# A change to a kernel

A Trainium2 kernel in Tile for eight cores. Each change is traced through the code before it is run; then its result is given, and at the end why.

## The inputs

From the reference program:

~~~python
kernel_name = 'mk_recurrent_d2_jaxref_r8_7eacc9'
~~~

The reference program's inputs, by name, type and shape, before any split over the cores:

~~~text
L0_attn_x: bfloat16 [4, 512, 128]
L0_attn_Wq: bfloat16 [128, 128]
L0_attn_Wk: bfloat16 [128, 128]
L0_attn_Wv: bfloat16 [128, 128]
L0_attn_Wo: bfloat16 [128, 128]
L0_attn_bo: bfloat16 [128]
L0_attn_wk_comp: bfloat16 [16]
L0_attn_wv_comp: bfloat16 [16]
L0_attn_pe: bfloat16 [16, 128]
L0_attn_Wg: bfloat16 [128, 3]
L0_attn_bg: bfloat16 [3]
L0_ffn_W1: bfloat16 [8, 128, 512]
L0_ffn_b1: bfloat16 [8, 512]
L0_ffn_W2: bfloat16 [8, 512, 128]
L0_ffn_b2: bfloat16 [8, 128]
L0_ffn_Wr: bfloat16 [128, 8]
L0_ffn_br: bfloat16 [8]
L1_attn_ln_w: bfloat16 [128]
L1_attn_ln_b: bfloat16 [128]
L1_attn_W_qkv: bfloat16 [128, 384]
L1_attn_b_qkv: bfloat16 [384]
L1_attn_W_proj: bfloat16 [128, 128]
L1_attn_b_proj: bfloat16 [128]
L1_ffn_gate_w: bfloat16 [128, 8]
L1_ffn_gate_b: bfloat16 [8]
L1_ffn_w1: bfloat16 [8, 128, 512]
L1_ffn_b1: bfloat16 [8, 512]
L1_ffn_w2: bfloat16 [8, 512, 128]
L1_ffn_b2: bfloat16 [8, 128]
~~~

## The kernel

This version passes the check below. Parts that the changes do not touch are left out, as marked.

~~~python
import functools
import ml_dtypes
import numpy as np
import concourse.bass as bass
import concourse.tile as tile
from concourse import mybir
from concourse.libnrt import (
    PhysicalAddress,
    get_dma_mask_from_physical,
    logical_to_physical_core_id,
)
F32 = mybir.dt.float32
BF = mybir.dt.bfloat16
U32 = mybir.dt.uint32
AF = mybir.ActivationFunctionType
ALU = mybir.AluOpType
AX = mybir.AxisListType
BIG = 1.0e30
SCALE = float(1.0 / np.sqrt(8.0))
EPS = 1e-5
# ... lines 21 to 27 left out
def _tables():
# ... lines 29 to 52 left out
    ident = np.eye(128, dtype=np.float32)
# ... lines 54 to 71 left out
    cneg = np.tile((-1e-30 * (np.arange(8) + 1))[None, :], (128, 1))
    iota8 = np.tile(np.arange(8)[None, :], (128, 1))
# ... lines 74 to 77 left out
def _ranks(arm):
    base = arm.logical - arm.logical % 8
    phys = [logical_to_physical_core_id(base + q, arm.node_id_4, trn_type="TRN2") for q in range(8)]
    return arm.logical % 8, phys
def _target(arm, rank):
    me, phys = _ranks(arm)
    pa = PhysicalAddress.from_phys(phys[rank], node_id=arm.node_id_4)
    return dict(
        pid=pa.pnc,
        routing_id=pa.rid,
        dma_engine_mask=get_dma_mask_from_physical(int(arm) % 128, phys[rank]),
    )
def kernel(tc, ins, outs):
    nc = tc.nc
    out = outs[0]
    v, sc, g, te = nc.vector, nc.scalar, nc.gpsimd, nc.tensor
# ... lines 94 to 105 left out
    with sb_cm as sb, ps_cm as psp, f_cm as fp, acc_cm as accp:
        cnt = [0]
        def T(shape, dt=BF, name=None):
            cnt[0] += 1
            return sb.tile(list(shape), dt, name=f"{name or 't'}_{cnt[0]}")
        def PS(shape, dt=F32):
            cnt[0] += 1
            return psp.tile(list(shape), dt, name=f"ps_{cnt[0]}", tag="ps")
        def PF(shape, dt=F32):
            cnt[0] += 1
            return fp.tile(list(shape), dt, name=f"pf_{cnt[0]}", tag="pf")
        def ACC(shape, dt=F32):
            cnt[0] += 1
            return accp.tile(list(shape), dt, name=f"acc_{cnt[0]}", tag="acc")
        def mm(o, l, r, start, stop, chk=False):
            return te.matmul(o, l, r, start=start, stop=stop, skip_group_check=not chk)
# ... lines 122 to 125 left out
        sc.dma_start(out=com[:], in_=t_com_a[:, :])
# ... lines 127 to 131 left out
        ident = com[:, 0:128]
# ... lines 133 to 145 left out
        cneg, iota8, kk16 = hf[:, 0:8], hf[:, 8:16], hf[:, 16:32]
        hm32, em32, id8, spos = hf[:, 32:36], hf[:, 36:40], hf[:, 40:48], hf[:, 48:56]
        sc.dma_start(out=W3[:, 256:384], in_=ins["L0_attn_Wv"][:, :])
        W1s, W2s = [], []
# ... lines 150 to 152 left out
        def load_w(L, n1, n2):
# ... lines 154 to 156 left out
            for hh in range(2):
                es = slice(4 * hh, 4 * hh + 4)
                nc.sync.dma_start(
                    out=W2s[L][:, es, :, :], in_=ins[n2][es, :, :].rearrange("e (p c) d -> p e c d", c=4)
# ... lines 161 to 165 left out
        rowb = T([128, 400], BF, "rowb")
        v.memset(rowb[:], 0.0)
        b1t = T([128, 8, 4], BF, "b1t")
        g.dma_start(out=wkv[0:16, 0:1], in_=ins["L0_attn_wk_comp"][:].unsqueeze(1))
        g.dma_start(out=wkv[0:16, 1:2], in_=ins["L0_attn_wv_comp"][:].unsqueeze(1))
        Wgr = T([128, 11], BF, "Wgr")
        g.dma_start(out=Wgr[:, 0:3], in_=ins["L0_attn_Wg"][:, :])
        g.dma_start(out=Wgr[:, 3:11], in_=ins["L0_ffn_Wr"][:, :])
        g.dma_start(out=rowb[0:1, 0:3], in_=ins["L0_attn_bg"][:].unsqueeze(0))
        g.dma_start(out=rowb[0:1, 3:11], in_=ins["L0_ffn_br"][:].unsqueeze(0))
        g.dma_start(out=pe[0:16, :], in_=ins["L0_attn_pe"][:, :])
        g.dma_start(out=b1t[:], in_=ins["L0_ffn_b1"].rearrange("e (p c) -> p e c", c=4))
# ... lines 178 to 184 left out
            in_=t_mask[bass.ds(half, 1), :, :].squeeze(0).rearrange("p (j k) -> p j k", j=8),
        )
        load_w(0, "L0_ffn_W1", "L0_ffn_W2")
        b2pad = T([128, 128], BF, "b2pad")
        g.memset(b2pad[:], 0.0)
        g.dma_start(out=b2pad[0:8, :], in_=ins["L0_ffn_b2"][:, :])
        g.dma_start(out=rowb[0:1, 16:144], in_=ins["L0_attn_bo"][:].unsqueeze(0))
        Wo = T([128, 128], BF, "Wo")
        nc.sync.dma_start(out=Wo[:], in_=ins["L0_attn_Wo"][:, :])
        xo = T([128, 2, 128], BF, "xo")
        nc.sync.dma_start(
            out=xo[:],
# ... lines 197 to 203 stand in the diff
        Wp = T([128, 128], BF, "Wp")
        nc.sync.dma_start(out=Wp[:], in_=ins["L1_attn_W_proj"][:, :])
        lnwb = T([128, 2], BF, "lnwb")
        g.dma_start(out=lnwb[:, 0:1], in_=ins["L1_attn_ln_w"][:].unsqueeze(1))
        g.dma_start(out=lnwb[:, 1:2], in_=ins["L1_attn_ln_b"][:].unsqueeze(1))
        bqk = T([128, 2], BF, "bqk")
        g.dma_start(out=bqk[:], in_=ins["L1_attn_b_qkv"][0:256].rearrange("(k p) -> p k", p=128))
        bv = T([1, 128], BF, "bv")
        g.dma_start(out=bv[:], in_=ins["L1_attn_b_qkv"][256:384].unsqueeze(0))
        gw = T([128, 8], BF, "gw")
        g.dma_start(out=gw[:], in_=ins["L1_ffn_gate_w"][:, :])
        gb = T([128, 8], BF, "gb")
        g.dma_start(out=gb[:], in_=ins["L1_ffn_gate_b"][:].partition_broadcast(128))
        b1o = T([128, 512], BF, "b1o")
        g.memset(b1o[:], 0.0)
        b2o = T([128, 128], BF, "b2o")
        g.memset(b2o[:], 0.0)
        g.dma_start(out=b1o[32:40, :], in_=ins["L1_ffn_b1"][:, :])
        g.dma_start(out=b2o[32:40, :], in_=ins["L1_ffn_b2"][:, :])
        g.dma_start(out=rowb[0:1, 144:272], in_=ins["L1_attn_b_proj"][:].unsqueeze(0))
        onerow = ident[:, 0:1].to_broadcast([128, 128])
        rwp = T([128, 2, 128], BF, "rwp")
        v.memset(rwp[:], 0.0)
# ... lines 227 to 236 left out
        negm0 = [T([128, 4, 32], BF, "negm0") for _ in range(2)]
        for t in range(2):
            v.memset(negm0[t][:], 0.0)
        V1 = T([128, 4, 16, 9], BF, "V1")
        g.memset(V1[:], 1.0)
        negm1 = T([128, 2, 4, 4, 32], BF, "negm1")
        g.memset(negm1[:], 0.0)
        wpad = T([128, 2, 128], BF, "wpad")
        g.memset(wpad[:], 0.0)
        every = [T([128, 7, 128], BF, "every") for _ in range(2)]
        for t in range(2):
            g.memset(every[t][:], 0.0)
        zoth = T([128, 256], BF, "zoth")
        cc_cm = tc.collective(
            replica_groups=GROUPS, shared_outs=[zoth[:], every[0][:], every[1][:]], sems=3
        )
        cc = cc_cm.__enter__()
        def rsqrt(var, rows, scale=1.0, bias=EPS, sgn=-0.5, name="rs"):
            l = T([128, rows], F32, name + "l")
            bt = T([128, 1], F32, name + "b")
            v.memset(bt[:], bias)
            sc.activation(l[:], var, AF.Ln, scale=scale, bias=bt[:])
            r = T([128, rows], F32, name)
            sc.activation(r[:], l[:], AF.Exp, scale=sgn)
            return r, l
# ... lines 262 to 290 left out
        for t in range(4):
            st6 = T([128, 6], F32, "st6")
            v.bn_stats(st6[:], xr[:, t, :])
            v.bn_aggr(mv[:, t, :], st6[:])
        rstd, _ = rsqrt(mv[:, :, 1], 4, name="rstd0")
        for t in range(4):
            v.tensor_scalar(xn[:, t, :], xr[:, t, :], mv[:, t, 0:1], rstd[:, t : t + 1], ALU.subtract, ALU.mult)
        xTp = PS([128, 512], BF)
        for t in range(4):
            te.transpose(xTp[:, 128 * t : 128 * t + 128], xn[:, t, :], ident)
        xnT = T([128, 512], BF, "xnT")
        v.tensor_copy(xnT[:, 256:512], xTp[:, bass.ds(half * 256, 256)])
        v.tensor_copy(xnT[:, 0:256], xTp[:, bass.ds((1 - half) * 256, 256)])
        Gp = PS([128, 4, 80])
        for t in range(4):
            mm(Gp[:, t, 0:72], xn[:, t, :], RT[:, t, :], True, True)
        Gq = PS([128, 8])
        for n_, t in enumerate(range(4)):
            mm(Gq[:], xn[:, t, :], trig[:, t, :], n_ == 0, n_ == 3)
        G = T([128, 8, 4, 8], BF, "G")
        sc.activation(
            G[:],
            Gp[:, :, 0:64].rearrange("p t (f b) -> p f t b", f=8),
            AF.Copy,
        )
        sc.activation(xcs[:, 64:96].rearrange("p (t b) -> p t b", t=4), Gp[:, :, 64:72], AF.Copy)
        Gqs = T([128, 8], BF, "Gqs")
        sc.activation(Gqs[:], Gq[:], AF.Copy)
        Up = PS([128, 4, 32])
        mm(Up[:], W3[:, 128:256], G[:, 0:4, :, :], True, False)
        mm(Up[:], W3s[:, 128:256], G[:, 4:8, :, :], False, True)
        Uq = PS([128, 4])
        mm(Uq[:], W3[:, 0:128], Gqs[:, 0:4], True, False)
        mm(Uq[:], W3s[:, 0:128], Gqs[:, 4:8], False, True)
        Um = T([128, 4, 32], F32, "Um")
        v.tensor_tensor(Um[:], Up[:], fm.unsqueeze(2).to_broadcast([128, 4, 32]), ALU.mult)
        Uqm = T([128, 4], F32, "Uqm")
        v.tensor_tensor(Uqm[:], Uq[:], fm, ALU.mult)
        ckf = T([128, 32], F32, "ckf")
        v.reduce_sum(ckf[:], Um[:].rearrange("p f n -> p n f"), axis=AX.X)
        qsum = T([128, 1], F32, "qsum")
        v.reduce_sum(qsum[:], Uqm[:], axis=AX.X)
        qsb = T([128, 1], BF, "qsb")
# ... lines 334 to 339 stand in the diff
        kp2 = PS([128, 512])
        mm(kp2[:], W3s[:, 128:256], xnT[:], True, True)
        kps = T([128, 2, 512], BF, "kps")
        sc.activation(kps[:, 0, :], kp[:], AF.Copy)
        sc.activation(kps[:, 1, :], kp2[:], AF.Copy)
        qp = PS([128, 2, 256])
        mm(qp[:, 0, :], W3[:, 0:128], xnT[:, 256:512], True, True)
        mm(qp[:, 1, :], W3s[:, 0:128], xnT[:, 256:512], True, True)
        q12 = T([128, 2, 256], BF, "q12")
        v.tensor_tensor(q12[:, 0, :], qp[:, 0, :], Ct[:, 256:512], ALU.mult)
        v.tensor_tensor(q12[:, 1, :], qp[:, 1, :], St[:, 256:512], ALU.mult)
        qT = T([128, 256], BF, "qT")
        v.tensor_tensor(qT[:], q12[:, 0, :], q12[:, 1, :], ALU.add)
        v.tensor_tensor(qk_s[:, 0, :], kps[:, 0, :], Ct, ALU.mult)
        v.tensor_tensor(qk_s[:, 1, :], kps[:, 1, :], St, ALU.mult)
        kT = T([128, 512], BF, "kT")
        v.tensor_tensor(kT[:], qk_s[:, 0, :], qk_s[:, 1, :], ALU.add)
# ... lines 357 to 360 left out
        for c in range(4):
            qv = qT[:].rearrange("p (j q) -> p j q", j=8)
            if c < 2:
                v.tensor_scalar(qbd[:, :, c, :], qv, hm32[:, c : c + 1], None, ALU.mult)
            else:
                sc.activation(qbd[:, :, c, :], qv, AF.Copy, scale=hm32[:, c : c + 1])
        sc.activation(kall[:, :, 64:96], kcs[:, 0:32].unsqueeze(1).to_broadcast([128, 8, 32]), AF.Copy)
        impp = PS([128, 32])
        mm(impp[:], qsb[:].to_broadcast([128, 128]), kcs[:, 0:32], True, True)
# ... lines 370 to 373 left out
        ix8 = T([128, 8], U32, "ix8")
        v.max_index(ix8[:], im8[:], imps[:])
        for i in range(2):
            idx = v.value_load(ix8[0:1, i : i + 1], min_val=0, max_val=31)
            col = (idx * 16 + (1 - half) * 256) % 512
            v.tensor_copy(
                kall[:, :, 96 + 8 * i : 104 + 8 * i],
                kT[:, bass.ds(col, 8)].unsqueeze(1).to_broadcast([128, 8, 8]),
            )
            v.tensor_copy(xcs[:, 96 + 8 * i : 104 + 8 * i], xnT[:, bass.ds(col, 8)])
# ... lines 384 to 386 left out
        v.scalar_tensor_tensor(
            pos[:],
            ixf[:].unsqueeze(2).to_broadcast([128, 2, 8]),
            16.0,
            kk16.rearrange("p (i k) -> p i k", i=2),
            ALU.mult,
            ALU.add,
        )
        v.tensor_tensor(
            msk2[:, :, 96:112],
            pos[:].rearrange("p i k -> p (i k)").unsqueeze(1).to_broadcast([128, 8, 16]),
            spos.unsqueeze(2).to_broadcast([128, 8, 16]),
            ALU.is_gt,
        )
        for hh in range(2):
            vp = PS([64, 4, 128])
            for k in range(4):
                j = 4 * hh + k
                mm(vp[:, k, :], xnT[:, 224 + 32 * j : 288 + 32 * j], W3[:, 256:384], True, True)
            sc.activation(
                Vw[:, 4 * hh : 4 * hh + 4, :, 0:8],
                vp[:].rearrange("p j (h d) -> p j h d", h=16),
                AF.Copy,
            )
        vcp = PS([128, 128])
        mm(vcp[:], xcs[:], W3[:, 256:384], True, False)
# ... lines 413 to 445 stand in the diff
        w1, w2 = W1s[0], W2s[0]
        w1v = w1[:].rearrange("p e (q c) -> p e q c", c=4)
        def ffn0_up(e):
            for c2 in range(2):
                hp = PF([128, 2, 256])
                for k in range(2):
                    c = 2 * c2 + k
                    mm(hp[:, k, :], w1v[:, e, :, c], xnT[:, 256:512], True, True)
                    sc.activation(hT[:, e, c, :], hp[:, k, :], AF.Relu, bias=b1f[:, e, c : c + 1])
        def ffn0_down(eh):
            for t in range(2):
                yp = PF([128, 4, 128])
                for k in range(4):
                    e = 4 * eh + k
                    for c in range(4):
                        mm(yp[:, k, :], hT[:, e, c, 128 * t : 128 * t + 128], w2[:, e, c, :], c == 0, c == 3)
                es = slice(4 * eh, 4 * eh + 4)
                v.tensor_tensor(
                    ys0[:, t, es, :],
                    yp[:],
                    rwp[:, t, es].unsqueeze(2).to_broadcast([128, 4, 128]),
                    ALU.mult,
                )
        def ffn0_sum():
            for t in range(2):
                mm(y0[:, t, :], rwT[:, 128 * t : 128 * t + 128], b2pad[:], t == 0, False)
            for t in range(2):
                for e in range(8):
                    mm(y0[:, t, :], ident, ys0[:, t, e, :], False, e == 7)
        gmx = T([128, 2], F32, "gmx")
        v.reduce_max(gmx[:], glg[:], axis=AX.X)
        v.tensor_tensor(glg[:], glg[:], gmx[:].unsqueeze(2).to_broadcast([128, 2, 3]), ALU.subtract)
        gex = T([128, 2, 3], F32, "gex")
        sc.activation(gex[:], glg[:], AF.Exp)
        gsm = T([128, 2], F32, "gsm")
        v.reduce_sum(gsm[:], gex[:], axis=AX.X)
        v.reciprocal(gsm[:], gsm[:])
        gat = T([128, 2, 3], F32, "gat")
        v.tensor_tensor(gat[:], gex[:], gsm[:].unsqueeze(2).to_broadcast([128, 2, 3]), ALU.mult)
        oT = T([128, 256], BF, "oT")
        PTs = []
        def l0_rows(t):
            R = T([128, 4, 4, 7], F32, "R")
            G4 = [slice(32 * i, 32 * i + 32) for i in range(4)]
            rps = [PS([128, 4, 112]) for _ in range(4)]
# ... lines 491 to 514 left out
            nTp = PS([128, 128], BF)
# ... lines 516 to 519 left out
        def l0_exp(t, nT):
            PT = T([112, 4, 4, 4, 32], BF, "PT")
            G4 = [slice(32 * i, 32 * i + 32) for i in range(4)]
            tps = [PS([112, 4, 128]) for _ in range(4)]
# ... lines 524 to 533 left out
            for i in range(4):
                sc.activation(
# ... lines 536 to 538 left out
                    scale=SCALE,
                )
            return PT
        def l0_pv(t, PT):
            ow = ACC([128, 16, 9])
            ocs = PS([128, 16, 18])
            for i in range(4):
                for c in range(4):
                    h = 4 * i + c
                    for k in range(4):
                        j = 4 * t + k
                        Q = slice(32 * k, 32 * k + 32)
                        te.matmul(
                            ow[Q, h, :], PT[0:64, i, k, c, :], Vw[:, j, h, :], start=True, stop=True,
                            skip_group_check=True, tile_position=(0, 32 * k),
                        )
                        te.matmul(
                            ocs[Q, h, :], PT[64:112, i, k, c, :], Vcs[64:112, h, :], start=True, stop=True,
                            skip_group_check=True, tile_position=(64, 32 * k),
                        )
            den = T([128, 3, 16], F32, "den")
            ocv = ocs[:].rearrange("p h (s k) -> p s h k", s=2)
            v.tensor_scalar(den[:, 0:2, :], ocv[:, :, :, 8], 1e-30, None, ALU.max)
            v.tensor_scalar(den[:, 2, :], ow[:, :, 8], 1e-30, None, ALU.max)
            v.reciprocal(den[:], den[:])
            v.tensor_tensor(
                den[:], den[:], gat[:, t, :].unsqueeze(2).to_broadcast([128, 3, 16]), ALU.mult
            )
            o3 = T([128, 3, 16, 8], BF, "o3")
            v.tensor_tensor(
                o3[:, 0:2], ocv[:, :, :, 0:8], den[:, 0:2].unsqueeze(3).to_broadcast([128, 2, 16, 8]), ALU.mult
            )
            v.tensor_tensor(
                o3[:, 2], ow[:, :, 0:8], den[:, 2].unsqueeze(2).to_broadcast([128, 16, 8]), ALU.mult
            )
            o01 = T([128, 128], BF, "o01")
            fl = o3[:].rearrange("p s h d -> p s (h d)")
            v.tensor_tensor(o01[:], fl[:, 0], fl[:, 1], ALU.add)
            v.tensor_tensor(o01[:], o01[:], fl[:, 2], ALU.add)
            oTp = PS([128, 128], BF)
            te.transpose(oTp[:], o01[:], ident)
            v.tensor_copy(oT[:, 128 * t : 128 * t + 128], oTp[:])
            s0 = PS([128, 128])
            mm(s0[:], oT[:, 128 * t : 128 * t + 128], Wo[:], True, False)
            mm(s0[:], onerow, rowb[:, 16:144], False, True)
            return s0
        def silu(src, name):
            e1 = T([128, 2, 128], F32, name + "e")
            yc = T([128, 2, 128], F32, name + "y")
            v.tensor_scalar(yc[:], src, -40.0, None, ALU.max)
            sc.activation(e1[:], yc[:], AF.Exp, scale=-1.0)
            sc.activation(e1[:], e1[:], AF.Ln, bias=1.0)
            sc.activation(e1[:], e1[:], AF.Exp, scale=-1.0)
            gt = T([128, 2, 128], F32, name + "g")
            v.tensor_tensor(gt[:], e1[:], src, ALU.mult)
            return gt
        nT0 = l0_rows(0)
# ... lines 596 to 640 stand in the diff
        g.tensor_scalar(Wl[:], Wqkv[:], lnw32[:], None, ALU.mult)
        bcp = PS([128, 2])
        for k in range(2):
            mm(bcp[:, k : k + 1], Wqkv[:, 128 * k : 128 * k + 128], lnwb[:, 1:2], True, True)
        bcol = T([128, 2], F32, "bcol")
        v.tensor_tensor(bcol[:], bcp[:], bqk[:], ALU.add)
        bqm = T([128, 4], F32, "bqm")
        v.tensor_scalar(bqm[:], hm32, bcol[:, 0:1], None, ALU.mult)
# ... lines 649 to 863 stand in the diff
        for t in range(2):
            nc.sync.dma_start(out=of[128 * t : 128 * t + 128, :], in_=res[t][:])
            nc.sync.dma_start(out=rest[:, :, t, :], in_=every[t][:])
~~~

## The check

Each version is built for the chip and then run in the instruction-level simulator with its race detector on. The run must end, and the outputs must be finite and agree with the reference within bounds. A version can fail by a data race, a semaphore race, a deadlock, NaN or inf, wrong values, a read of memory that it has not written, or a refusal by the build. The simulator fills memory that was never written with NaN and refuses most reads of bytes that still belong to an earlier tile. Tile gives a tile its slot at its first write; tiles of one tag take their slots in the order in which the code first writes them, while other ready work may be reordered; a deadlock over slots is found when the kernel is built.

## Change 1, to the kernel above

~~~diff
--- before.py
+++ after.py
@@ -197,7 +197,7 @@
             in_=x_in[0, bass.ds(half * 256, 256), :].rearrange("(t p) d -> p t d", p=128),
         )
         b1f = T([128, 8, 4], F32, "b1f")
-        v.tensor_copy(b1f[:], b1t[:])
+        g.tensor_copy(b1f[:], b1t[:])
         Wqkv = T([128, 384], BF, "Wqkv")
         nc.sync.dma_start(out=Wqkv[:], in_=ins["L1_attn_W_qkv"][:, :])
         load_w(1, "L1_ffn_w1", "L1_ffn_w2")
@@ -334,6 +334,33 @@
         v.tensor_copy(qsb[:], qsum[:])
         kcs = T([128, 48], BF, "kcs")
         v.tensor_scalar(kcs[:, 0:32], ckf[:], pecs[:], None, ALU.add)
+        lgp = PF([128, 2, 11])
+        for t in range(2):
+            mm(lgp[:, t, :], xnT[:, 256 + 128 * t : 384 + 128 * t], Wgr[:], True, False)
+            mm(lgp[:, t, :], onerow, rowb[:, 0:11], False, True)
+        sr = T([128, 2, 8], F32, "sr")
+        v.tensor_tensor(sr[:], lgp[:, :, 3:11], cneg.unsqueeze(1).to_broadcast([128, 2, 8]), ALU.max)
+        glg = T([128, 2, 3], F32, "glg")
+        v.tensor_copy(glg[:], lgp[:, :, 0:3])
+        m8 = T([128, 2, 8], F32, "m8")
+        for t in range(2):
+            v.max(m8[:, t, :], sr[:, t, :])
+        rmask = T([128, 2, 8], F32, "rmask")
+        v.tensor_tensor(rmask[:], sr[:], m8[:, :, 1:2].to_broadcast([128, 2, 8]), ALU.is_ge)
+        rd = T([128, 2, 8], F32, "rd")
+        v.tensor_tensor(rd[:], sr[:], m8[:, :, 0:1].to_broadcast([128, 2, 8]), ALU.subtract)
+        rex = T([128, 2, 8], F32, "rex")
+        sc.activation(rex[:], rd[:], AF.Exp)
+        v.tensor_tensor(rex[:], rex[:], rmask[:], ALU.mult)
+        rsum = T([128, 2], F32, "rsum")
+        v.reduce_sum(rsum[:], rex[:], axis=AX.X)
+        v.reciprocal(rsum[:], rsum[:])
+        v.tensor_tensor(rwp[:, :, 0:8], rex[:], rsum[:].unsqueeze(2).to_broadcast([128, 2, 8]), ALU.mult)
+        rwTp = PF([128, 256], BF)
+        for t in range(2):
+            te.transpose(rwTp[:, 128 * t : 128 * t + 128], rwp[:, t, :], ident)
+        rwT = T([128, 256], BF, "rwT")
+        v.tensor_copy(rwT[:], rwTp[:])
         qk_s = T([128, 2, 512], BF, "k12")
         kp = PS([128, 512])
         mm(kp[:], W3[:, 128:256], xnT[:], True, True)
@@ -413,33 +440,6 @@
         mm(vcp[:], wvp[:], pe[:], False, True)
         v.tensor_copy(Vcs[64:96, :, 0:8], vcp[64:96, :].rearrange("p (h d) -> p h d", h=16))
         v.tensor_copy(Vcs[96:112, :, 9:17], vcp[96:112, :].rearrange("p (h d) -> p h d", h=16))
-        lgp = PS([128, 2, 11])
-        for t in range(2):
-            mm(lgp[:, t, :], xnT[:, 256 + 128 * t : 384 + 128 * t], Wgr[:], True, False)
-            mm(lgp[:, t, :], onerow, rowb[:, 0:11], False, True)
-        sr = T([128, 2, 8], F32, "sr")
-        v.tensor_tensor(sr[:], lgp[:, :, 3:11], cneg.unsqueeze(1).to_broadcast([128, 2, 8]), ALU.max)
-        glg = T([128, 2, 3], F32, "glg")
-        v.tensor_copy(glg[:], lgp[:, :, 0:3])
-        m8 = T([128, 2, 8], F32, "m8")
-        for t in range(2):
-            v.max(m8[:, t, :], sr[:, t, :])
-        rmask = T([128, 2, 8], F32, "rmask")
-        v.tensor_tensor(rmask[:], sr[:], m8[:, :, 1:2].to_broadcast([128, 2, 8]), ALU.is_ge)
-        rd = T([128, 2, 8], F32, "rd")
-        v.tensor_tensor(rd[:], sr[:], m8[:, :, 0:1].to_broadcast([128, 2, 8]), ALU.subtract)
-        rex = T([128, 2, 8], F32, "rex")
-        sc.activation(rex[:], rd[:], AF.Exp)
-        v.tensor_tensor(rex[:], rex[:], rmask[:], ALU.mult)
-        rsum = T([128, 2], F32, "rsum")
-        v.reduce_sum(rsum[:], rex[:], axis=AX.X)
-        v.reciprocal(rsum[:], rsum[:])
-        v.tensor_tensor(rwp[:, :, 0:8], rex[:], rsum[:].unsqueeze(2).to_broadcast([128, 2, 8]), ALU.mult)
-        rwTp = PS([128, 256], BF)
-        for t in range(2):
-            te.transpose(rwTp[:, 128 * t : 128 * t + 128], rwp[:, t, :], ident)
-        rwT = T([128, 256], BF, "rwT")
-        v.tensor_copy(rwT[:], rwTp[:])
         y0 = ACC([128, 2, 128])
         hT = T([128, 8, 4, 256], BF, "hT0")
         ys0 = T([128, 2, 8, 128], BF, "ys0")
@@ -596,45 +596,6 @@
         nT1 = l0_rows(1)
         PT0 = l0_exp(0, nT0)
         PT1 = l0_exp(1, nT1)
-        s0s = [l0_pv(t, PT) for t, PT in ((0, PT0), (1, PT1))]
-        for e in range(8):
-            ffn0_up(e)
-            if e == 4:
-                ffn0_down(0)
-        ffn0_down(1)
-        ffn0_sum()
-        g0 = silu(y0[:], "g0")
-        x1 = T([128, 2, 128], F32, "x1")
-        for t in range(2):
-            tmp = T([128, 128], F32, "tmp")
-            v.tensor_tensor(tmp[:], g0[:, t, :], s0s[t][:], ALU.mult)
-            v.tensor_tensor(x1[:, t, :], tmp[:], xo[:, t, :], ALU.add)
-        mv1 = T([128, 2, 2], F32, "mv1")
-        for t in range(2):
-            st6 = T([128, 6], F32, "st6b")
-            v.bn_stats(st6[:], x1[:, t, :])
-            v.bn_aggr(mv1[:, t, :], st6[:])
-        rs, lrs = rsqrt(mv1[:, :, 1], 2, scale=1.0 + EPS, bias=EPS * EPS, name="rs1")
-        rstd1, _ = rsqrt(mv1[:, :, 1], 2, name="rstd1")
-        irs = T([128, 2], F32, "irs")
-        sc.activation(irs[:], lrs[:], AF.Exp, scale=0.5)
-        ir2 = T([128, 2], F32, "ir2")
-        v.tensor_tensor(ir2[:], irs[:], rstd1[:], ALU.mult)
-        zn = T([128, 2, 128], BF, "zn")
-        z = T([128, 2, 128], F32, "z")
-        for t in range(2):
-            v.tensor_scalar(zn[:, t, :], x1[:, t, :], mv1[:, t, 0:1], rs[:, t : t + 1], ALU.subtract, ALU.mult)
-        zTp = PS([128, 256], BF)
-        for t in range(2):
-            te.transpose(zTp[:, 128 * t : 128 * t + 128], zn[:, t, :], ident)
-        zT = T([128, 256], BF, "zT")
-        v.tensor_copy(zT[:], zTp[:])
-        for t in range(2):
-            v.tensor_scalar(z[:, t, :], x1[:, t, :], mv1[:, t, 0:1], rstd1[:, t : t + 1], ALU.subtract, ALU.mult)
-        for arm in tc.SwitchCoreId([mybir.EngineType.Pool], n=256):
-            me, _ = _ranks(arm)
-            cc.remote_dma(zoth[:], zT[:], remote_sem=cc.sems[0], **_target(arm, me ^ 1))
-            cc.wait_inc(cc.sems[0], 16, acquire=[zoth[:]])
         Wl = T([128, 384], BF, "Wl")
         lnw32 = T([128, 1], F32, "lnw32")
         g.tensor_copy(lnw32[:], lnwb[:, 0:1])
@@ -649,215 +610,329 @@
         bvp = PS([1, 128])
         mm(bvp[:], lnwb[:, 1:2], Wqkv[:, 256:384], True, True)
         v.tensor_tensor(rowb[0:1, 272:400], bvp[:], bv[:], ALU.add)
-        qp1 = PS([128, 256])
-        mm(qp1[:], Wl[:, 0:128], zT[:], True, True)
-        qb1 = T([128, 4, 256], BF, "qb1")
-        for c in range(4):
-            sc.activation(
-                qb1[:, c, :], qp1[:], AF.Identity, bias=bqm[:, c : c + 1], scale=hm32[:, c : c + 1]
+        s0s = [l0_pv(t, PT) for t, PT in ((0, PT0), (1, PT1))]
+        for e in range(8):
+            ffn0_up(e)
+            if e == 4:
+                ffn0_down(0)
+        ffn0_down(1)
+        ffn0_sum()
+        g0 = silu(y0[:], "g0")
+        x1 = T([128, 2, 128], F32, "x1")
+        for t in range(2):
+            tmp = T([128, 128], F32, "tmp")
+            v.tensor_tensor(tmp[:], g0[:, t, :], s0s[t][:], ALU.mult)
+            v.tensor_tensor(x1[:, t, :], tmp[:], xo[:, t, :], ALU.add)
+        def l1():
+            mv1 = T([128, 2, 2], F32, "mv1")
+            for t in range(2):
+                st6 = T([128, 6], F32, "st6b")
+                v.bn_stats(st6[:], x1[:, t, :])
+                v.bn_aggr(mv1[:, t, :], st6[:])
+            rs, lrs = rsqrt(mv1[:, :, 1], 2, scale=1.0 + EPS, bias=EPS * EPS, name="rs1")
+            rstd1, _ = rsqrt(mv1[:, :, 1], 2, name="rstd1")
+            irs = T([128, 2], F32, "irs")
+            sc.activation(irs[:], lrs[:], AF.Exp, scale=0.5)
+            ir2 = T([128, 2], F32, "ir2")
+            v.tensor_tensor(ir2[:], irs[:], rstd1[:], ALU.mult)
+            zn = T([128, 2, 128], BF, "zn")
+            z = T([128, 2, 128], F32, "z")
+            for t in range(2):
+                v.tensor_scalar(zn[:, t, :], x1[:, t, :], mv1[:, t, 0:1], rs[:, t : t + 1], ALU.subtract, ALU.mult)
+            zTp = PS([128, 256], BF)
+            for t in range(2):
+                te.transpose(zTp[:, 128 * t : 128 * t + 128], zn[:, t, :], ident)
+            zT = T([128, 256], BF, "zT")
+            v.tensor_copy(zT[:], zTp[:])
+            for t in range(2):
+                g.tensor_scalar(z[:, t, :], x1[:, t, :], mv1[:, t, 0:1], rstd1[:, t : t + 1], ALU.subtract, ALU.mult)
+            for arm in tc.SwitchCoreId([mybir.EngineType.Pool], n=256):
+                me, _ = _ranks(arm)
+                cc.remote_dma(zoth[:], zT[:], remote_sem=cc.sems[0], **_target(arm, me ^ 1))
+                cc.wait_inc(cc.sems[0], 16, acquire=[zoth[:]])
+            lp = PS([128, 2, 8])
+            for t in range(2):
+                mm(lp[:, t, :], zT[:, 128 * t : 128 * t + 128], gw[:], True, True)
+            qp1 = PS([128, 256])
+            mm(qp1[:], Wl[:, 0:128], zT[:], True, True)
+            qb1 = T([128, 4, 256], BF, "qb1")
+            def qmask(c):
+                sc.activation(
+                    qb1[:, c, :], qp1[:], AF.Identity, bias=bqm[:, c : c + 1], scale=hm32[:, c : c + 1]
+                )
+            k1 = T([128, 512], BF, "k1")
+            k1x = T([128, 4, 512], BF, "k1x")
+            def kproj(src, o):
+                kp_ = PS([128, 256])
+                mm(kp_[:], Wl[:, 128:256], src, True, True)
+                sc.activation(k1[:, 256 * o : 256 * o + 256], kp_[:], AF.Identity, bias=bcol[:, 1:2])
+                ks = slice(256 * o, 256 * o + 256)
+                for c in range(4):
+                    g.tensor_scalar(
+                        k1x[:, c, ks], k1[:, ks], hm32[:, c : c + 1], em32[:, c : c + 1], ALU.mult, ALU.add
+                    )
+            def vproj(src, o):
+                vp_ = PS([128, 2, 128])
+                for t in range(2):
+                    mm(vp_[:, t, :], src[:, 128 * t : 128 * t + 128], Wl[:, 256:384], True, False)
+                    mm(vp_[:, t, :], onerow, rowb[:, 272:400], False, True)
+                sc.activation(
+                    V1[:, 2 * o : 2 * o + 2, :, 0:8], vp_[:].rearrange("p t (h d) -> p t h d", h=16), AF.Copy
+                )
+            lg = T([128, 2, 8], F32, "lg")
+            for t in range(2):
+                v.scalar_tensor_tensor(lg[:, t, :], lp[:, t, :], ir2[:, t : t + 1], gb[:], ALU.mult, ALU.add)
+            n8 = T([128, 2, 8], F32, "n8")
+            i8 = T([128, 2, 8], U32, "i8")
+            for t in range(2):
+                v.max(n8[:, t, :], lg[:, t, :])
+                v.max_index(i8[:, t, :], n8[:, t, :], lg[:, t, :])
+            ld = T([128, 2, 8], F32, "ld")
+            v.tensor_tensor(ld[:], lg[:], n8[:, :, 0:1].to_broadcast([128, 2, 8]), ALU.subtract)
+            qmask(0)
+            kproj(zT[:], 0)
+            lex = T([128, 2, 8], F32, "lex")
+            sc.activation(lex[:], ld[:], AF.Exp)
+            d2 = T([128, 2], F32, "d2")
+            v.tensor_tensor(d2[:], n8[:, :, 1], n8[:, :, 0], ALU.subtract)
+            p2 = T([128, 2], F32, "p2")
+            sc.activation(p2[:], d2[:], AF.Exp)
+            lsum = T([128, 2], F32, "lsum")
+            v.reduce_sum(lsum[:], lex[:], axis=AX.X)
+            v.reciprocal(lsum[:], lsum[:])
+            i2f = T([128, 2, 2], F32, "i2f")
+            v.tensor_copy(i2f[:], i8[:, :, 0:2])
+            dif = T([128, 2], F32, "dif")
+            v.tensor_tensor(dif[:], i2f[:, :, 1], i2f[:, :, 0], ALU.subtract)
+            v.tensor_scalar(dif[:], dif[:], 0.0, None, ALU.max)
+            v.tensor_scalar(p2[:], p2[:], 0.0, None, ALU.is_gt)
+            v.tensor_tensor(dif[:], dif[:], p2[:], ALU.mult)
+            v.tensor_tensor(dif[:], dif[:], i2f[:, :, 0], ALU.add)
+            oh = T([128, 2, 8], F32, "oh")
+            v.tensor_tensor(
+                oh[:],
+                iota8.unsqueeze(1).to_broadcast([128, 2, 8]),
+                dif[:].unsqueeze(2).to_broadcast([128, 2, 8]),
+                ALU.is_equal,
             )
-        k1 = T([128, 512], BF, "k1")
-        k1x = T([128, 4, 512], BF, "k1x")
-        def kv1(src, o):
-            kp_ = PS([128, 256])
-            mm(kp_[:], Wl[:, 128:256], src, True, True)
-            sc.activation(k1[:, 256 * o : 256 * o + 256], kp_[:], AF.Identity, bias=bcol[:, 1:2])
-            for c in range(4):
-                eng = g if c % 2 or o == 0 else v
-                ks = slice(256 * o, 256 * o + 256)
-                eng.tensor_scalar(
-                    k1x[:, c, ks], k1[:, ks], hm32[:, c : c + 1], em32[:, c : c + 1], ALU.mult, ALU.add
+            v.tensor_copy(wpad[:, :, 32:40], oh[:])
+            v.tensor_tensor(lsum[:], lsum[:], ir2[:], ALU.mult)
+            v.tensor_tensor(lex[:], lex[:], oh[:], ALU.mult)
+            v.tensor_tensor(
+                wpad[:, :, 0:8], lex[:], lsum[:].unsqueeze(2).to_broadcast([128, 2, 8]), ALU.mult
+            )
+            vproj(zT[:], 0)
+            warm = ACC([128, 512])
+            for _ in range(6):
+                mm(warm[:], ident, k1[:, 0:256].unsqueeze(1).to_broadcast([128, 2, 256]), True, True)
+            wTp = PS([128, 256], BF)
+            for t in range(2):
+                te.transpose(wTp[:, 128 * t : 128 * t + 128], wpad[:, t, :], ident)
+            wT = T([128, 256], BF, "wT")
+            v.tensor_copy(wT[:], wTp[:])
+            qmask(1)
+            xe1 = T([128, 8, 256], BF, "xe1")
+            for e2 in (1, 0, 3, 2):
+                bp_ = PF([128, 2, 256])
+                for k in range(2):
+                    e = 2 * e2 + k
+                    mm(bp_[:, k, :], ident[:, e : e + 1].to_broadcast([128, 128]), wT[:], True, True)
+                src, eng = bp_, v
+                if e2 % 2:
+                    src, eng = T([128, 2, 256], BF, "wb"), g
+                    sc.activation(src[:], bp_[:], AF.Copy)
+                eng.tensor_tensor(
+                    xe1[:, 2 * e2 : 2 * e2 + 2, :],
+                    src[:],
+                    zT[:].unsqueeze(1).to_broadcast([128, 2, 256]),
+                    ALU.mult,
                 )
-            vp_ = PS([128, 2, 128])
-            for t in range(2):
-                mm(vp_[:, t, :], src[:, 128 * t : 128 * t + 128], Wl[:, 256:384], True, False)
-                mm(vp_[:, t, :], onerow, rowb[:, 272:400], False, True)
-            sc.activation(
-                V1[:, 2 * o : 2 * o + 2, :, 0:8], vp_[:].rearrange("p t (h d) -> p t h d", h=16), AF.Copy
-            )
-        kv1(zT[:], 0)
-        lp = PS([128, 2, 8])
-        for t in range(2):
-            mm(lp[:, t, :], zT[:, 128 * t : 128 * t + 128], gw[:], True, True)
-        lg = T([128, 2, 8], F32, "lg")
-        for t in range(2):
-            v.scalar_tensor_tensor(lg[:, t, :], lp[:, t, :], ir2[:, t : t + 1], gb[:], ALU.mult, ALU.add)
-        n8 = T([128, 2, 8], F32, "n8")
-        i8 = T([128, 2, 8], U32, "i8")
-        for t in range(2):
-            v.max(n8[:, t, :], lg[:, t, :])
-            v.max_index(i8[:, t, :], n8[:, t, :], lg[:, t, :])
-        ld = T([128, 2, 8], F32, "ld")
-        v.tensor_tensor(ld[:], lg[:], n8[:, :, 0:1].to_broadcast([128, 2, 8]), ALU.subtract)
-        lex = T([128, 2, 8], F32, "lex")
-        sc.activation(lex[:], ld[:], AF.Exp)
-        d2 = T([128, 2], F32, "d2")
-        v.tensor_tensor(d2[:], n8[:, :, 1], n8[:, :, 0], ALU.subtract)
-        p2 = T([128, 2], F32, "p2")
-        sc.activation(p2[:], d2[:], AF.Exp)
-        lsum = T([128, 2], F32, "lsum")
-        v.reduce_sum(lsum[:], lex[:], axis=AX.X)
-        v.reciprocal(lsum[:], lsum[:])
-        i2f = T([128, 2, 2], F32, "i2f")
-        v.tensor_copy(i2f[:], i8[:, :, 0:2])
-        dif = T([128, 2], F32, "dif")
-        v.tensor_tensor(dif[:], i2f[:, :, 1], i2f[:, :, 0], ALU.subtract)
-        v.tensor_scalar(dif[:], dif[:], 0.0, None, ALU.max)
-        v.tensor_scalar(p2[:], p2[:], 0.0, None, ALU.is_gt)
-        v.tensor_tensor(dif[:], dif[:], p2[:], ALU.mult)
-        v.tensor_tensor(dif[:], dif[:], i2f[:, :, 0], ALU.add)
-        oh = T([128, 2, 8], F32, "oh")
-        v.tensor_tensor(
-            oh[:],
-            iota8.unsqueeze(1).to_broadcast([128, 2, 8]),
-            dif[:].unsqueeze(2).to_broadcast([128, 2, 8]),
-            ALU.is_equal,
-        )
-        v.tensor_copy(wpad[:, :, 32:40], oh[:])
-        v.tensor_tensor(lsum[:], lsum[:], ir2[:], ALU.mult)
-        v.tensor_tensor(lex[:], lex[:], oh[:], ALU.mult)
-        v.tensor_tensor(
-            wpad[:, :, 0:8], lex[:], lsum[:].unsqueeze(2).to_broadcast([128, 2, 8]), ALU.mult
-        )
-        wTp = PS([128, 256], BF)
-        for t in range(2):
-            te.transpose(wTp[:, 128 * t : 128 * t + 128], wpad[:, t, :], ident)
-        wT = T([128, 256], BF, "wT")
-        v.tensor_copy(wT[:], wTp[:])
-        kv1(zoth[:], 1)
-        res = [T([128, 128], BF, "res") for _ in range(2)]
-        def l1_rows(t, c):
-            row = (8 * c + 8) % 32
-            rps = [PS([128, 512]) for _ in range(4)]
-            for i in range(4):
+            kproj(zoth[:], 1)
+            qmask(2)
+            qmask(3)
+            res = [T([128, 128], BF, "res") for _ in range(2)]
+            w1, w2 = W1s[1], W2s[1]
+            w1v1 = w1[:].rearrange("p e (q c) -> p e q c", c=4)
+            b1ov = b1o[:].rearrange("p (q c) -> p q c", c=4)
+            hT1 = T([128, 4, 256], BF, "hT1")
+            ys = T([128, 2, 8, 128], BF, "ys")
+            us = [(t, c) for t in range(2) for c in range(4)]
+            rps, qxs, PTs1, os_, hps, ysr = {}, {}, {}, {}, {}, {}
+            def R(u, i):
+                t, c = us[u]
                 P = slice(32 * i, 32 * i + 32)
-                mm(rps[i][:], qb1[P, c, 128 * t : 128 * t + 128], k1[P, :], True, True)
-            for i in range(4):
+                rps[u, i] = PS([128, 512])
+                mm(rps[u, i][:], qb1[P, c, 128 * t : 128 * t + 128], k1[P, :], True, True)
+            def r(u, i):
+                t, c = us[u]
+                row = (8 * c + 8) % 32
                 with nc.allow_low_precision(reason="softmax shift"):
-                    v.tensor_reduce(negm1[:, t, c, i, row : row + 1], rps[i][:], AX.X, ALU.max, negate=True)
-            nTp = PS([128, 128], BF)
-            te.transpose(nTp[:], negm1[:, t, c].rearrange("p i r -> p (i r)"), ident)
-            qx = T([128, 128], BF, "qx")
-            v.tensor_tensor(qx[:], nTp[:], qb1[:, c, 128 * t : 128 * t + 128], ALU.add)
-            return qx
-        def l1_exp(t, c, qx):
-            PT = T([128, 4, 4, 128], BF, "PT1")
-            for i2 in range(2):
+                    v.tensor_reduce(negm1[:, t, c, i, row : row + 1], rps[u, i][:], AX.X, ALU.max, negate=True)
+            def TR(u):
+                t, c = us[u]
+                qxs[u] = PS([128, 128], BF)
+                te.transpose(qxs[u][:], negm1[:, t, c].rearrange("p i r -> p (i r)"), ident)
+            def QX(u):
+                t, c = us[u]
+                qx = T([128, 128], BF, "qx")
+                v.tensor_tensor(qx[:], qxs[u][:], qb1[:, c, 128 * t : 128 * t + 128], ALU.add)
+                qxs[u] = qx
+            def E(u, i2):
+                t, c = us[u]
+                if i2 == 0:
+                    PTs1[u] = T([128, 4, 4, 128], BF, "PT1")
+                PT, qx = PTs1[u], qxs[u]
                 tps = [PF([128, 4, 128]) for _ in range(2)]
                 for kt in range(4):
                     for k in range(2):
                         i = 2 * i2 + k
                         P = slice(32 * i, 32 * i + 32)
-                        mm(
-                            tps[k][:, kt, :], k1x[P, c, 128 * kt : 128 * kt + 128], qx[P, :], kt == 0, kt == 3
-                        )
+                        mm(tps[k][:, kt, :], k1x[P, c, 128 * kt : 128 * kt + 128], qx[P, :], kt == 0, kt == 3)
                 for k in range(2):
                     sc.activation(PT[:, 2 * i2 + k, :, :], tps[k][:], AF.Exp, scale=SCALE)
-            return PT
-        def l1_pv(c, PT, o):
-            for i in range(4):
-                h = 4 * i + c
-                for kt in range(4):
-                    mm(o[:, h, :], PT[:, i, kt, :], V1[:, kt, h, :], kt == 0, kt == 3)
-        def l1_out(t, o):
-            rc = T([128, 16], F32, "rc")
-            v.reciprocal(rc[:], o[:, :, 8])
-            on = T([128, 128], BF, "on")
-            v.tensor_tensor(
-                on[:].rearrange("p (h d) -> p h d", h=16),
-                o[:, :, 0:8],
-                rc[:].unsqueeze(2).to_broadcast([128, 16, 8]),
-                ALU.mult,
-            )
-            oTp = PS([128, 128], BF)
-            te.transpose(oTp[:], on[:], ident)
-            oT1 = T([128, 128], BF, "oT1")
-            v.tensor_copy(oT1[:], oTp[:])
-            sp = PS([128, 128])
-            mm(sp[:], oT1[:], Wp[:], True, False)
-            mm(sp[:], onerow, rowb[:, 144:272], False, True)
-            s1 = T([128, 128], F32, "s1")
-            v.tensor_tensor(s1[:], z[:, t, :], sp[:], ALU.add)
-            v.tensor_tensor(s1[:], s1[:], g1[:, t, :], ALU.mult)
-            v.tensor_tensor(res[t][:], s1[:], x1[:, t, :], ALU.add)
-            for arm in tc.SwitchCoreId([mybir.EngineType.Pool], n=256):
-                me, phys = _ranks(arm)
-                if me != 0:
-                    cc.remote_dma(
-                        every[t][:, me - 1, :], res[t][:], remote_sem=cc.sems[1 + t], **_target(arm, 0)
-                    )
-                else:
-                    n_in = sum(
-                        get_dma_mask_from_physical(phys[q], phys[0]).bit_count() for q in range(1, 8)
-                    )
-                    cc.wait_inc(cc.sems[1 + t], n_in, acquire=[every[t][:]])
-        us = [(t, c) for t in range(2) for c in range(4)]
-        os_ = [ACC([128, 16, 9]), None]
-        qxs = {0: l1_rows(*us[0]), 1: l1_rows(*us[1])}
-        xe1 = T([128, 8, 256], BF, "xe1")
-        for e2 in range(4):
-            bp_ = PF([128, 2, 256])
-            for k in range(2):
-                e = 2 * e2 + k
-                mm(bp_[:, k, :], ident[:, e : e + 1].to_broadcast([128, 128]), wT[:], True, True)
-            src, eng = bp_, v
-            if e2 % 2:
-                src, eng = T([128, 2, 256], BF, "wb"), g
-                sc.activation(src[:], bp_[:], AF.Copy)
-            eng.tensor_tensor(
-                xe1[:, 2 * e2 : 2 * e2 + 2, :],
-                src[:],
-                zT[:].unsqueeze(1).to_broadcast([128, 2, 256]),
-                ALU.mult,
-            )
-        w1, w2 = W1s[1], W2s[1]
-        w1v1 = w1[:].rearrange("p e (q c) -> p e q c", c=4)
-        b1ov = b1o[:].rearrange("p (q c) -> p q c", c=4)
-        hT1 = T([128, 4, 256], BF, "hT1")
-        for c2 in range(2):
-            hp = PF([128, 2, 256])
-            for k in range(2):
-                c = 2 * c2 + k
+            def V(u):
+                t, c = us[u]
+                if c == 0:
+                    os_[t] = ACC([128, 16, 9])
+                for i in range(4):
+                    h = 4 * i + c
+                    for kt in range(4):
+                        mm(os_[t][:, h, :], PTs1[u][:, i, kt, :], V1[:, kt, h, :], kt == 0, kt == 3)
+            def up(c):
+                if c % 2 == 0:
+                    hps[0] = ACC([128, 2, 256])
+                hp, k = hps[0], c % 2
                 for e in range(8):
                     mm(hp[:, k, :], w1v1[:, e, :, c], xe1[:, e, :], e == 0, False)
                 mm(hp[:, k, :], b1ov[:, :, c], wT[:], False, True)
-            sc.activation(hT1[:, 2 * c2 : 2 * c2 + 2, :], hp[:], AF.Relu)
-        y1 = ACC([128, 2, 128])
-        ys = T([128, 2, 8, 128], BF, "ys")
-        for t in range(2):
-            for eh in range(2):
-                yp = PF([128, 4, 128])
+            def up_ev(c):
+                sc.activation(hT1[:, c - 1 : c + 1, :], hps[0][:], AF.Relu)
+            def down(t, eh):
+                ysr[0] = ACC([128, 4, 128])
                 for c in range(4):
                     mm(
-                        yp[:],
+                        ysr[0][:],
                         hT1[:, c, 128 * t : 128 * t + 128],
                         w2[:, 4 * eh : 4 * eh + 4, c, :],
                         c == 0,
                         c == 3,
                     )
-                ysr = T([128, 4, 128], BF, "ysr")
-                sc.activation(ysr[:], yp[:], AF.Copy)
+            def down_ev(t, eh):
+                yr = T([128, 4, 128], BF, "ysr")
+                sc.activation(yr[:], ysr[0][:], AF.Copy)
                 g.tensor_tensor(
                     ys[:, t, 4 * eh : 4 * eh + 4, :],
-                    ysr[:],
+                    yr[:],
                     oh[:, t, 4 * eh : 4 * eh + 4].unsqueeze(2).to_broadcast([128, 4, 128]),
                     ALU.mult,
                 )
-        for t in range(2):
-            mm(y1[:, t, :], wT[:, 128 * t : 128 * t + 128], b2o[:], t == 0, False)
-        for t in range(2):
-            for e in range(8):
-                mm(y1[:, t, :], ident, ys[:, t, e, :], False, e == 7)
-        g1 = silu(y1[:], "g1")
-        for n, (t, c) in enumerate(us):
-            PT = l1_exp(t, c, qxs[n])
-            if n + 2 < 8:
-                qxs[n + 2] = l1_rows(*us[n + 2])
-            if n == 4:
-                os_[1] = ACC([128, 16, 9])
-            l1_pv(c, PT, os_[t])
-            if c == 3:
-                l1_out(t, os_[t])
+            def ysum():
+                y1 = ACC([128, 2, 128])
+                for t in range(2):
+                    mm(y1[:, t, :], wT[:, 128 * t : 128 * t + 128], b2o[:], t == 0, False)
+                for t in range(2):
+                    for e in range(8):
+                        mm(y1[:, t, :], ident, ys[:, t, e, :], False, e == 7)
+                return y1
+            oTs, sps = {}, {}
+            def out_norm(t):
+                o = os_[t]
+                rc = T([128, 16], F32, "rc")
+                v.reciprocal(rc[:], o[:, :, 8])
+                on = T([128, 128], BF, "on")
+                v.tensor_tensor(
+                    on[:].rearrange("p (h d) -> p h d", h=16),
+                    o[:, :, 0:8],
+                    rc[:].unsqueeze(2).to_broadcast([128, 16, 8]),
+                    ALU.mult,
+                )
+                return on
+            def out_proj(t, on):
+                oTp = PS([128, 128], BF)
+                te.transpose(oTp[:], on[:], ident)
+                oT1 = T([128, 128], BF, "oT1")
+                v.tensor_copy(oT1[:], oTp[:])
+                sp = PS([128, 128])
+                mm(sp[:], onerow, rowb[:, 144:272], True, False)
+                mm(sp[:], oT1[:], Wp[:], False, True)
+                s1 = T([128, 128], F32, "s1")
+                v.tensor_tensor(s1[:], z[:, t, :], sp[:], ALU.add)
+                return s1
+            def out_fin(t, s1, g1):
+                v.tensor_tensor(s1[:], s1[:], g1[:, t, :], ALU.mult)
+                v.tensor_tensor(res[t][:], s1[:], x1[:, t, :], ALU.add)
+                for arm in tc.SwitchCoreId([mybir.EngineType.Pool], n=256):
+                    me, phys = _ranks(arm)
+                    if me != 0:
+                        cc.remote_dma(
+                            every[t][:, me - 1, :], res[t][:], remote_sem=cc.sems[1 + t], **_target(arm, 0)
+                        )
+                    else:
+                        n_in = sum(
+                            get_dma_mask_from_physical(phys[q], phys[0]).bit_count() for q in range(1, 8)
+                        )
+                        cc.wait_inc(cc.sems[1 + t], n_in, acquire=[every[t][:]])
+            for i in range(4):
+                R(0, i)
+            vproj(zoth[:], 1)
+            upF = {0: (0, 1), 1: (2,), 2: (3,)}
+            dnF = {3: (0, 0), 4: (0, 1), 5: (1, 0), 6: (1, 1)}
+            for u in range(8):
+                if u >= 2:
+                    V(u - 2)
+                if u >= 1:
+                    TR(u - 1)
+                for c in upF.get(u, ()):
+                    up(c)
+                if u in dnF:
+                    down(*dnF[u])
+                if u == 7:
+                    y1 = ysum()
+                r(u, 0)
+                r(u, 1)
+                if u >= 1:
+                    QX(u - 1)
+                r(u, 2)
+                r(u, 3)
+                if u < 7:
+                    R(u + 1, 0)
+                    R(u + 1, 1)
+                if u >= 1:
+                    E(u - 1, 0)
+                for c in upF.get(u, ()):
+                    if c % 2:
+                        up_ev(c)
+                if u in dnF:
+                    down_ev(*dnF[u])
+                if u < 7:
+                    R(u + 1, 2)
+                    R(u + 1, 3)
+                if u >= 1:
+                    E(u - 1, 1)
+                if u == 5:
+                    on0 = out_norm(0)
+            V(6)
+            TR(7)
+            e1 = T([128, 2, 128], F32, "g1e")
+            yc = T([128, 2, 128], F32, "g1y")
+            v.tensor_scalar(yc[:], y1[:], -40.0, None, ALU.max)
+            QX(7)
+            sc.activation(e1[:], yc[:], AF.Exp, scale=-1.0)
+            sc.activation(e1[:], e1[:], AF.Ln, bias=1.0)
+            sc.activation(e1[:], e1[:], AF.Exp, scale=-1.0)
+            g1 = T([128, 2, 128], F32, "g1g")
+            v.tensor_tensor(g1[:], e1[:], y1[:], ALU.mult)
+            E(7, 0)
+            E(7, 1)
+            out_fin(0, out_proj(0, on0), g1)
+            V(7)
+            on1 = out_norm(1)
+            out_fin(1, out_proj(1, on1), g1)
+            return res
+        with tc.manual_schedule(
+            engines={mybir.EngineType.PE, mybir.EngineType.Activation, mybir.EngineType.DVE}
+        ):
+            res = l1()
         cc_cm.__exit__(None, None, None)
         of = out[:, :, :].rearrange("b s d -> (b s) d")
         rest = of[256:2048, :].rearrange("(r t p) d -> p r t d", p=128, t=2)
~~~

### Trace

1. Inventory, in diff order.
   - `b1f` is copied on Pool.
   - The gate/router block (`lgp`…`rwT`) moves up, and its two PSUM tiles go from tag "ps" to "pf".
   - The `Wl`/`bcol`/`bqm`/`bvp` block moves ahead of `l0_pv`.
   - Layer 1 becomes `l1()`, run under `tc.manual_schedule` for PE, Activation and DVE. Its pieces include `R`, `r`, `TR`, `QX`, `E`, `V`, `up`, `down` and `ysum`.
   - `z` and all of `k1x` go to Pool; `hp`, `ysr` and a new `warm` use tag "acc"; the `sp` terms are swapped.

2. `g.tensor_copy(b1f[:], b1t[:])`: both operands are SBUF tiles, bf16 to fp32. `g.tensor_copy(lnw32[:], lnwb[:, 0:1])` has the same form. `b1t` is written by the DMA above it, so the operand is legal and written.

3. Moved router block. Are all its sources written? `xnT` is copied before `Gp`; `Wgr`, `rowb[0:1, 0:11]` and the `rowb` memset come from the prologue; `rwp` is memset by `v.memset(rwp[:], 0.0)`; `cneg` is in `hf`. `lgp` takes 88 bytes and `rwTp` 512 bytes per partition, each inside a bank. `lgp` is last read by `v.tensor_copy(glg[:], ...)` and `rwTp` by the `rwT` copy, so both "pf" slots come back before `ffn0_up`. Later readers (`glg` in `gmx`, `rwT` in `ffn0_sum`) keep their names.

4. Moved `Wl` block: `bqk`, `bv`, `lnwb`, `Wqkv` and `hm32` all come from earlier loads. `rowb[0:1, 272:400]` is disjoint from columns 16:144, which `l0_pv` reads. `bcp` and `bvp` are evacuated by DVE on the spot.

5. Names in `l1()`. `w1, w2 = W1s[1], W2s[1]` are now locals, so the closures of `ffn0_up` and `ffn0_down` keep layer 0. `e1`, `yc`, `y1`, `on0` and `g1` are assigned before use: `y1` at u=7, `on0` at u=5. `res` is returned for the output DMAs.

6. Pool operands: `z` reads `x1`, `mv1`, `rstd1`, all SBUF. `k1x` reads `k1`, `hm32`, `em32`. The Trainium skill's PSUM page bars GpSimd from PSUM; where Pool handles `xe1` or `ys`, ACT first copies to `wb` or `ysr`. Legal.

7. Fixed order makes slot cycles possible: can "ps" lock up? `l0_rows` allocates four `rps` together, so there are likely at least four slots; take four. Before the loop come `zTp`, `lp`, `qp1`, `kp_`, `vp_`, `wTp`, `kp_`. `qp1` lasts until `qmask(3)`, which precedes `R(0,·)`. `R(0,0..3)` fill four, then `vproj(zoth[:], 1)` needs one. It waits for `r(0,0)`; DVE has only the `xe1` products before that, none waiting on later PE work. It opens.

8. Trip u=0 ends with `R(1,0..3)` taking all four slots. At u=1, `TR(0)` needs a slot and gets it from `r(1,0)`. DVE order is `r(1,0)`, `r(1,1)`, `QX(0)`, `r(1,2)`, `r(1,3)`, so the release comes before the wait on `TR(0)`. `R(2,0)` and `R(2,1)` use slots freed by `r(1,1)` and `QX(0)`; `R(2,2)` and `R(2,3)` use those of `r(1,2)` and `r(1,3)`. Middle trips repeat this. At u=7 there is no next `R`, and `TR(7)`, `oTp`, `sp` find freed slots. No circle with four.

9. "acc", on PE: `warm`, hp(0,1) at u=0, hp(2,3) from u=1, `os_[0]` at u=2, `ysr` at u=3, 4, 5, `os_[1]` at u=6, `ysr` at u=6, `y1` at u=7. With two slots, hp(0,1) leaves at `up_ev(1)` in u=0, and hp(2,3) stays across `V(0)` until `up_ev(3)` in u=2. So `os_[0]` takes the first slot and `ysr` the second. `out_norm(0)` ends `os_[0]` after u=5, before `V(4)`. `ysr` at u=6 is emptied by `down_ev(1, 1)` before `y1`. Two suffice. With one, `V(0)` would wait for `up_ev(3)`, which needs `up(3)` behind `V(0)`: a deadlock. The pool sizes are in left-out lines. The printed layer 0 uses of "acc" do not fix the count; two beside four "ps" and two "pf" fills eight banks.

10. "pf": `E` holds two `tps`, exactly as the old `l1_exp`. ACT's `Exp` empties them before the next `E` half. `bp_` tiles are emptied by ACT or DVE in turn. `hp` no longer competes here.

11. Cross-engine circles at the tail. `ysum` at u=7 needs Pool's product from `down_ev(1, 1)`, whose ACT copy sits at u=6 behind `E(5,0)`; PE issues that `E` earlier. `V(6)` needs the exps of `E(6,1)`, issued at u=7. `TR(7)` then feeds `QX(7)`; DVE's `yc` before it needs only `y1`. ACT's three silu activations need `yc`, then `E(7,·)` follows. All these data edges point backward in code order.

12. Pool and the exchange: `remote_dma` sends `zT` before its own `wait_inc` of 16, so partners do not wait on each other's later work. Pool products falling behind this wait are not needed for `zT`. The `every` sends depend on `res[t]`, after all needed Pool work for that half; semaphore counts are unchanged.

13. Accumulation flags. `up(1)` starts in the same bank after `up(0)` has closed, and a start clears bits, not data, so the first half survives. `V` completes each head before the next start. `E` starts at `kt == 0` only, so the later columns overwrite cleared bits. `sp` starts with the bias and adds the product. `hT1[:, c - 1 : c + 1]` gives 0:2 and 2:4, filled before `down(0, 0)` at u=3.

14. `warm` is written by six closed matmuls from written `k1[:, 0:256]`, 512 columns in one bank, and never read. The next tile in that slot is also written by PE. The rhs shape [2,256] against [512] has 512 elements on each side, as `Up` already pairs [4,32] with [4,4,8].

15. Row tiles: each `R(u, i)` and each `tps[k]` has its own tile, and slot reuse passes through a DVE or ACT read. `vproj` follows a read too. No same-bank overlap of row tiles appears.

16. Weighing: no certain fault was found. The riskiest new access is `os_[0]` opening at u=2 while hp(2,3) is open; `up_ev(1)` frees its slot if "acc" has two. The forecast is a pass, with a slot deadlock as the remaining doubt.

Verdict before the run: it passes the check (chance of passing: 80 in 100).

### Result

The version passed the check.

## Why change 1 passed

A near version deadlocked:

~~~text
concourse.bass_interp.DeadlockException: Deadlock detected!
Tile ps_318_2188 (needed by I-2189, InstMatmult from kernel.py::852) is waiting for a slot of tag 'ps' of pool 'ps' (bufs=4); all of that tag's slots are held by ps_308_2152, ps_309_2154, ps_314_2172, ps_315_2174.
If the tiles on a line above must be live at the same time, raise bufs= for their tag or give some of them another tag.
Core 0, ins I-2191, InstTensorCopy from kernel.py::854 deadlocked waiting for instruction I-2189, InstMatmult from kernel.py::852 to complete in instruction I-2191
[cut]
~~~

From that version to this one:

~~~diff
--- before.py
+++ after.py
@@ -912,6 +912,4 @@
                 if u == 5:
                     on0 = out_norm(0)
-                if u == 6:
-                    s1_0 = out_proj(0, on0)
             V(6)
             TR(7)
@@ -927,5 +925,5 @@
             E(7, 0)
             E(7, 1)
-            out_fin(0, s1_0, g1)
+            out_fin(0, out_proj(0, on0), g1)
             V(7)
             on1 = out_norm(1)
~~~

The riskiest place is "ps", which the message gives as `bufs=4`. In `l1()`, each trip with u < 7 ends with all four slots held by `R(u + 1, 0)` to `R(u + 1, 3)`, and only `r(u + 1, i)` on DVE releases them.

The near version called `out_proj(0, on0)` at the end of u=6. Its `te.transpose(oTp[:], ...)` needed a slot. Its `v.tensor_copy(oT1[:], oTp[:])` stood on DVE ahead of `r(7, 0)`, whose order `tc.manual_schedule` fixes. The copy waited for the transpose, the transpose for a slot, and the slot for a reduction behind the copy. The message matches: I-2189, an InstMatmult, lacks a slot, and I-2191, an InstTensorCopy, waits for it. The holders ps_308, ps_309 and ps_314, ps_315 are likely the four `R(7, i)`; the numbers between them fit two "pf" tiles, `PT1` and `ysr`.

In this version `out_fin(0, out_proj(0, on0), g1)` follows `E(7, 1)`. By then `r(7, 0)` to `r(7, 3)` and `QX(7)` precede the copy on DVE, and no further `R` is issued. `TR(u - 1)` is safe at full slots because `r(u, 0)` precedes `QX(u - 1)`. The rule comes from the message and the code order.

On a chip. No chip run of this version is shown, and a pass in the simulator leaves that open.

The trace in hindsight. The forecast was right. Step 8 decided it, with "`TR(7)`, `oTp`, `sp` find freed slots"; the near run shows why that placement matters.

Step 7, "DVE has only the xe1 products before that": false. The gate chain and the `wT` copy also precede `r(0,0)` there, though the PE work they need all stands earlier.

Step 12, "Pool products falling behind this wait": false. By default `cc.wait_inc` executes nothing and holds no engine; later uses of `zoth` on this core wait.

Step 7's four "ps" slots are confirmed by the message. Steps 9 and 10 guessed two slots each for "acc" and "pf", whose sizes are left out; the pass bears them out, since one slot would deadlock `V(0)` in "acc" or `E` in "pf", and four "ps" banks of eight leave four for both.

To carry over. When engines are put under a manual order, check at each new PSUM tile that the instruction freeing its slot stands, on its own engine, ahead of any instruction that waits for that tile.
